# A change to a kernel

A Trainium2 kernel in raw Bass. Each change is traced through the code before it is run; then its result is given, and at the end why.

## The inputs

From the reference program:

~~~python
kernel_name = 'mk_seq_postln_d1_jaxref_r8_e687d2'
_drawn_inputs = setup_inputs
def setup_inputs(seed: int=0):
    np.random.seed(seed)
    _w = jnp.asarray
    def _L0_attn_setup():
        import jax, jax.numpy as jnp
        import numpy as np
        DIM = 128
        HEADS = 16
        HEAD_DIM = DIM // HEADS
        FEAT = 32
        B, N = (4, 512)
        def _elu1(x):
            return jnp.where(x > 0, x + 1.0, jnp.exp(x))
        key = jax.random.key(seed)
        k_x, k_qkv, k_proj, k_wo, k_bo = jax.random.split(key, 5)
        x = jax.random.normal(k_x, (B, N, DIM), dtype=jnp.float32)
        w_qkv = jax.random.normal(k_qkv, (DIM, 3 * DIM), dtype=jnp.float32) * (1.0 / np.sqrt(DIM))
        proj_matrix = jax.random.normal(k_proj, (HEADS, HEAD_DIM, FEAT), dtype=jnp.float32) * (1.0 / np.sqrt(HEAD_DIM))
        w_out = jax.random.normal(k_wo, (DIM, DIM), dtype=jnp.float32) * (1.0 / np.sqrt(DIM))
        b_out = jax.random.normal(k_bo, (DIM,), dtype=jnp.float32) * 0.01
        return {'x': x, 'w_qkv': w_qkv, 'proj_matrix': proj_matrix, 'w_out': w_out, 'b_out': b_out}
    _L0_attn_in = _L0_attn_setup()
    def _L0_ffn_setup():
        import jax, jax.numpy as jnp
        import numpy as np
        B, S, H, F, E = (4, 256, 128, 512, 8)
        key = jax.random.key(seed)
        ks = jax.random.split(key, 8)
        s = 1.0 / np.sqrt(H)
        sf = 1.0 / np.sqrt(F)
        return {'x': jax.random.normal(ks[0], (B, S, H), jnp.float32), 'wr': jax.random.uniform(ks[1], (H, E), jnp.float32, -s, s), 'br': jax.random.uniform(ks[2], (E,), jnp.float32, -s, s), 'w1': jax.random.uniform(ks[3], (E, H, F), jnp.float32, -s, s), 'b1': jax.random.uniform(ks[4], (E, F), jnp.float32, -s, s), 'w2': jax.random.uniform(ks[5], (E, F, H), jnp.float32, -sf, sf), 'b2': jax.random.uniform(ks[6], (E, H), jnp.float32, -sf, sf)}
    _L0_ffn_in = _L0_ffn_setup()
    _d = {'L0_attn_x': _L0_attn_in['x'], 'L0_attn_w_qkv': _L0_attn_in['w_qkv'], 'L0_attn_proj_matrix': _L0_attn_in['proj_matrix'], 'L0_attn_w_out': _L0_attn_in['w_out'], 'L0_attn_b_out': _L0_attn_in['b_out'], 'L0_ffn_wr': _L0_ffn_in['wr'], 'L0_ffn_br': _L0_ffn_in['br'], 'L0_ffn_w1': _L0_ffn_in['w1'], 'L0_ffn_b1': _L0_ffn_in['b1'], 'L0_ffn_w2': _L0_ffn_in['w2'], 'L0_ffn_b2': _L0_ffn_in['b2']}
    _x0 = _d['L0_attn_x']
    _d['L0_attn_x'] = jax.random.normal(jax.random.fold_in(jax.random.key(seed), 1), (4, 1024, 128), dtype=_x0.dtype)
    del _x0
    return _d
def setup_inputs(seed=0):
    import zlib
    import numpy as np
    out = dict(_drawn_inputs(seed))
    spreads = {}
    factors = {'L0_ffn_b1': 3.144}
    for name, (base, spread) in spreads.items():
        noise = np.random.default_rng([zlib.crc32(name.encode()), seed]).standard_normal(out[name].shape)
        drawn = base * np.exp(spread * noise) if base else spread * noise
        out[name] = jnp.asarray(drawn.astype(out[name].dtype))
    for name, factor in factors.items():
        out[name] = (out[name] * factor).astype(out[name].dtype)
    return out
~~~

## The kernel

This version passes the check below. Parts that the changes do not touch are left out, as marked.

~~~python
from contextlib import ExitStack
import concourse.bass as bass
from concourse import mybir
F32 = mybir.dt.float32
F32R = mybir.dt.float32r
BF16 = mybir.dt.bfloat16
I32 = mybir.dt.int32
ALU = mybir.AluOpType
ACT = mybir.ActivationFunctionType
AX = mybir.AxisListType
ENG = mybir.EngineType
P = 128
LN_EPS = 1e-5
DEN_EPS = 1e-8
def build(nc, x, w_qkv, proj, w_out, b_out, wr, br, w1, b1, w2, b2, out):
    B, N, D = x.shape
    H, HD, F = proj.shape
    E, _, FF = w1.shape
    T = B * N // P
    TB = N // P
    GT = 4
    G = T // GT
# ... lines 23 to 25 left out
    CD = HC * HD
    FC = FF // P
    NT = T + E - 1
    CAP = B * N + P
    RW = D + 4
# ... lines 31 to 35 left out
    sorted_rows = nc.dram_tensor("sorted_rows", [E * CAP, RW], F32, kind="Internal").ap()
    ctx = ExitStack()
    with ctx:
        def sb(name, shape, dt=F32):
            return ctx.enter_context(nc.sbuf_tensor(name, shape, dt))
        def sem(name):
            return ctx.enter_context(nc.semaphore(name))
        pair = [ctx.enter_context(nc.psum_tensor(f"pair{i}", [P, 1024], F32)) for i in range(3)]
        bank = [pair[i // 2][:, (i % 2) * 512:(i % 2 + 1) * 512] for i in range(6)]
        bank += [ctx.enter_context(nc.psum_tensor(f"bank{i}", [P, 512], F32)) for i in range(6, 8)]
        ident = sb("ident", [P, P])
        before = sb("before", [P, P], BF16)
# ... lines 48 to 70 left out
        WB = 6
# ... lines 72 to 78 left out
        region_up = sb("region_up", [P, E])
# ... lines 80 to 90 left out
        XR = 4
# ... lines 92 to 96 left out
        res = sb("res", [P, 2, GT, D])
# ... lines 98 to 100 left out
        rstd = sb("rstd", [P, 2, GT])
        shift = sb("shift", [P, 2, GT])
        x1 = sb("x1", [P, XR, GT, RW])
# ... lines 104 to 111 left out
        next_row = sb("next_row", [P, E])
        row_of = sb("row_of", [P, GT, E])
        row_pick = sb("row_pick", [P, GT, E])
        dest = sb("dest", [P, XR, GT], I32)
        used_i = sb("used_i", [1, E], I32)
        tiles_i = sb("tiles_i", [1, E], I32)
        tiles_f = sb("tiles_f", [1, E])
        ones_e = sb("ones_e", [1, E])
        first_tiles = sb("first_tiles", [1, E])
        left = sb("left", [1, E])
        kept = sb("kept", [1, E - 1])
        base = sb("base", [1, 1])
        tiles_end = sb("tiles_end", [1, E + 1])
        jump = sb("jump", [1, E - 1])
        tile_no = sb("tile_no", [1, NT])
        past = sb("past", [1, NT, E - 1])
        past_jump = sb("past_jump", [1, NT, E - 1])
        t_expert = sb("t_expert", [1, NT])
        t_jump = sb("t_jump", [1, NT])
        t_row = sb("t_row", [1, NT])
        row_tab = sb("row_tab", [1, NT], I32)
        w_tab = sb("w_tab", [1, NT], I32)
        e_tab = sb("e_tab", [1, NT], I32)
        PR = 8
        PC = 3
        NPF = E * CAP // (P * PR * PC)
        assert NPF * P * PR * PC == E * CAP
# ... lines 139 to 141 left out
        xs_more = x_all[:, :, :].rearrange("p t d -> p (t d)")[:, 0:(NT - XS) * RW].rearrange("p (t w) -> p t w", w=RW)
        xsT = sb("xsT", [P, 2, P])
        stats3 = sb("stats3", [P, 6])
        mv3 = sb("mv3", [P, NT, 2])
        ve3 = sb("ve3", [P, NT])
        rstd3 = sb("rstd3", [P, NT])
# ... lines 148 to 212 left out
        x1_ready = sem("x1_ready")
# ... lines 214 to 221 left out
        row_ready = sem("row_ready")
        pick_ready = sem("pick_ready")
        next_ready = sem("next_ready")
        dest_ready = sem("dest_ready")
        scattered = [sem(f"scattered{i}") for i in range(XR)]
        tab_step = sem("tab_step")
# ... lines 228 to 246 left out
        def offset(eng, kind, table, t, most, first=TAB_A):
            if t == 0:
                eng.wait_ge(tab_step, first)
            if t == NA:
                eng.wait_ge(tab_step, TAB_A + TAB_B)
            return nc.values_load(table[0:1, t:t + 1], engines=(kind,), min_val=0, max_val=most,
                                  skip_runtime_bounds_check_because="made on the chip from counts that add up")
        def product(out, weights, moving, spans, start=True):
            for w, m in ((0, 0), (0, 1), (1, 0)):
                for to, of in spans:
                    last = nc.tensor.matmul(out[:, to], weights[:, w, :], moving[:, m, of], start=(start and w + m == 0), stop=(w == 1))
            return last
# ... lines 259 to 268 left out
        kv_bank, xT_bank = bank[6], bank[7]
        def kvT_pair(b):
            return ((b + 1) * TB + 4) % 3 if b < B - 1 else 2
        kexp = qexp
        hT = qfeat[:, 0, 2:4, :]
        q_bank = [bank[7], bank[0], bank[1], bank[2]]
        num_bank, den_bank = bank[3], bank[6]
        o_tiles = pair[2][:, :].rearrange("p (a f) -> p a f", a=2)[:, :, 0:2 * (D + E)].rearrange("p a (i f) -> p a i f", i=2)
        def rank_slots(g):
            return bank[5 if g < G - 3 else 7][:, 384:384 + (GT + 1) * E]
        xs_bank, h_bank, y_bank = bank[0], [bank[1], bank[2]], [bank[3], bank[6], bank[4], bank[5]]
        GA = 5
        NA = -((E * (P - 1) - GA * GT * P) // P)
# ... lines 282 to 288 stand in the diff
        @block.sync
        def _(sp):
            def load_x(g):
                sp.dma_start(x_all[:, g * GT:(g + 1) * GT, :], x_groups[g]).then_inc(x_loaded[g], 16)
            sp.dma_start(wqkv_sb[:, :], w_qkv).then_inc(w_in, 16)
            sp.dma_start(proj_sb[:, :], proj.rearrange("h d f -> (h d) f")).then_inc(proj_in, 16)
            sp.dma_start(wr_sb[:, :], wr).then_inc(wr_in, 16)
            load_x(0)
            sp.dma_start(wout_sb[:, 0:D], w_out).then_inc(wout_in, 16)
            sp.dma_start(bout_col[:, :], b_out.rearrange("(d a) -> d a", a=1)).then_inc(wout_in, 16)
            sp.dma_start(b1_rows[:, :], b1.rearrange("e (c p) -> (e c) p", p=P)).then_inc(b1_in, 16)
            load_x(1)
# ... lines 301 to 314 left out
            sp.dma_start(w2_parts[:, :, FF:FF + D], b2.unsqueeze(0).to_broadcast([P, E, D])).then_inc(ffn_in, 16)
            w1_pieces = w1.rearrange("e h (c d) -> (e h c) d", d=P)
            def load_rows(t):
                reach(sp, xs_turned, t - XS + 1)
                at = offset(sp, ENG.SP, row_tab, t, E * CAP - P)
                sp.dma_start(row_slot(t), sorted_rows[bass.ds(at, P), :]).then_inc(xs_loaded[t % XS], 16)
            def load_weights(t):
                reach(sp, hid_pre, t - WB + 1)
                at = offset(sp, ENG.SP, e_tab, t, (E - 1) * FF, TAB_E)
                sp.dma_start(w1_slot[:, t % WB, :], w1_pieces[bass.ds(at, FF), :].rearrange("(p c) d -> p (c d)", c=FC)
                             ).then_inc(w1_loaded[t % WB], 16)
            for t in range(4):
# ... lines 327 to 335 stand in the diff
            for i in range(XR):
                sp.wait_ge(scattered[i], 16 * GT * G // XR)
            sp.wait_ge(res_ready, G)
            for t in range(NA, NT):
                load_rows(t)
                if t + 2 < NT:
                    load_weights(t + 2)
            sp.wait_ge(stored, 16 * NT)
        @block.gpsimd
        def _(pool):
            g_ = nc.gpsimd
# ... lines 347 to 355 left out
            g_.affine_select(out=ident[:, :], in_=ident[:, :], compare_op=ALU.is_equal, fill=0.0, base=0,
                             pattern=[[-1, P]], channel_multiplier=1).then_inc(ident_ready, 1)
            g_.affine_select(out=head_mask[:, :], in_=head_mask[:, :], compare_op=ALU.is_ge, fill=0.0, base=0,
# ... lines 359 to 362 left out
            g_.affine_select(out=head_mask[:, :], in_=head_mask[:, :], compare_op=ALU.is_ge, fill=0.0, base=HD - 1,
# ... lines 364 to 368 left out
            g_.memset(ones_e[:, :], 1.0)
            g_.memset(tiles_end[:, :], 0.0)
            pool.wait_ge(zeroed, 6)
            g_.memset(same_tile[:, :, 0:1], 0.0)
            g_.affine_select(out=before[:, :], in_=before[:, :], compare_op=ALU.is_gt, fill=0.0, base=0,
                             pattern=[[1, P]], channel_multiplier=-1)
            g_.affine_select(out=block_mask[:, :], in_=block_mask[:, :], compare_op=ALU.is_ge, fill=0.0, base=0,
                             pattern=[[0, 2 * C], [-F, HC], [0, HD]], channel_multiplier=1).then_inc(zeroed, 1)
            pool.wait_ge(zeroed, 7)
            g_.affine_select(out=block_mask[:, :], in_=block_mask[:, :], compare_op=ALU.is_ge, fill=0.0, base=F - 1,
                             pattern=[[0, 2 * C], [F, HC], [0, HD]], channel_multiplier=-1)
            g_.iota(region[:, :], pattern=[[CAP, E]], base=0, channel_multiplier=0, allow_small_or_imprecise_dtypes=True)
            g_.iota(next_row[:, :], pattern=[[CAP, E]], base=0, channel_multiplier=0, allow_small_or_imprecise_dtypes=True)
            g_.iota(tile_no[:, :], pattern=[[1, NT]], base=0, channel_multiplier=0, allow_small_or_imprecise_dtypes=True)
            g_.iota(region_up[:, :], pattern=[[CAP, E]], base=1 - P, channel_multiplier=0,
# ... lines 384 to 386 left out
            g_.iota(pad_rows[:, :, D:D + 1].bitcast(I32), pattern=[[0, PR], [0, 1]], base=NO_TOKEN, channel_multiplier=0).then_inc(pads_ready, 1)
            g_.memset(x1[:, :, :, :], 0.0).then_inc(zeroed, 1)
            def residual_base(g):
                tiles = slice(g * GT, (g + 1) * GT)
                pool.wait_ge(x_turned, (g + 1) * GT)
                g_.tensor_tensor(x_all[:, tiles, :], x_all[:, tiles, :],
                                 bout_sb[:, :].unsqueeze(1).to_broadcast([P, GT, D]), ALU.add).then_inc(xb_done, 1)
            def score_base(g):
# ... lines 395 to 398 left out
                g_.tensor_tensor(x_score[:, tiles, :], vals[:, at:at + GT, D:D + E],
                                 bout_score[:, :].unsqueeze(1).to_broadcast([P, GT, E]), ALU.add).then_inc(xw_ready, 1)
            def inverse_deviation(g):
                par = g % 2
                pool.wait_ge(ve_ready, g + 1)
                reach(pool, x1_ready, g - 1)
                g_.tensor_tensor(rstd[:, par, :], var_eps[:, par, :], minus_half[:, :], ALU.pow).then_inc(rstd_ready, 1)
            def token_numbers(g):
                ring = g % XR
                if g == 0:
                    pool.wait_ge(zeroed, 9)
                if g >= XR:
                    pool.wait_ge(scattered[ring], 16 * GT * (g // XR))
                g_.iota(x1[:, ring, :, D:D + 1].bitcast(I32), pattern=[[P, GT], [0, 1]], base=g * GT * P,
                        channel_multiplier=1).then_inc(number_ready, 1)
            def scatter(g, tiles):
                ring = g % XR
                pool.wait_ge(dest_ready, g + 1)
                pool.wait_ge(x1_ready, g + 1)
# ... lines 418 to 420 left out
                for i in tiles:
                    g_.indirect_dma_start(out=sorted_rows, out_offset=bass.IndirectOffsetOnAxis(ap=dest[:, ring, i:i + 1], axis=0),
                                          in_=x1[:, ring, i, :], in_offset=None).then_inc(scattered[ring], 16)
# ... lines 424 to 441 left out
            def pair_sum(u):
# ... lines 443 to 446 left out
                g_.tensor_tensor(ksum[:, n % 2, :], kfeat[:, at, :], kfeat[:, at + 1, :], ALU.add).then_inc(ksum_ready, 1)
# ... lines 448 to 476 left out
        def _(pe):
            mm = nc.tensor.matmul
            def keep_awake(n):
                for _ in range(n):
                    mm(bank[5][:, :], ones_bf[:, :], share[:, :].to_broadcast([P, 512]), start=True, stop=True)
# ... lines 482 to 485 left out
            for i in range(2):
                nc.tensor.transpose(bank[0][:, i * P:(i + 1) * P], wqkv_sb[:, i * D:(i + 1) * D], ident[:, :]).then_inc(w_turned, 1)
# ... lines 488 to 492 left out
            feature_weights(1, bank[2][:, :])
            pe.wait_ge(wr_in, 16)
            mm(bank[3][:, 0:E], mean_of[:, :], wr_sb[:, :], start=True, stop=True).then_inc(wr_mean, 1)
# ... lines 496 to 514 left out
            def add_to(a, weights, feats, start, stop):
                for k in range(C):
                    heads = slice(k * CD, (k + 1) * CD)
                    last = mm(kv_bank[heads, a * P:(a + 1) * P], weights(heads), feats[:, k * P:(k + 1) * P],
                              start=start, stop=stop, skip_group_check=True)
                return last
# ... lines 521 to 533 left out
            def turn_kv(b):
                pe.wait_ge(kvT_kept, b + 1)
                pe.wait_ge(k_done, min((b + 1) * TB + 2, T))
                for a in range(2):
                    last = nc.tensor.transpose(kvT_part[kvT_pair(b)][:, a * P:(a + 1) * P], kvT[:, a * P:(a + 1) * P], ident[:, :])
                last.then_inc(kvT_turned, 1)
            def other_weights():
                feature_weights(0, bank[5][:, :])
                pe.wait_ge(wout_in, 16 * 2)
                nc.tensor.transpose(bank[4][:, 0:P], wout_sb[:, 0:D], ident[:, :]).then_inc(wout_turned, 1)
                pe.wait_ge(b1_in, 16)
                nc.tensor.transpose(bank[6][:, 0:E * FC], b1_rows[:, :], ident[0:E * FC, 0:E * FC]).then_inc(b1_turned, 1)
            def score_weights():
                pe.wait_ge(woutT_ready, 1)
                pe.wait_ge(wr_mid_ready, 1)
                mm(bank[4][:, P:P + E], woutT[:, :], wr_mid[:, :], start=True, stop=True)
                mm(bank[4][:, P + E:P + 2 * E], bout_col[:, :].to_broadcast([P, P]), wr_mid[:, :], start=True, stop=True).then_inc(wout_pre, 1)
# ... lines 551 to 583 left out
            def attend(g):
# ... lines 585 to 588 left out
                for a in range(2):
                    for k in range(C):
                        heads = slice(k * CD, (k + 1) * CD)
                        at = (b * 2 + a) * D + k * CD
                        last = mm((den_bank, num_bank)[a == 0][heads, :], kv_diag[:, at:at + CD], qfeat[:, g % 2, k, :],
                                  start=True, stop=True, skip_group_check=True)
                last.then_inc(attn_pre, 1)
            def stay_awake(n, out):
                for _ in range(n):
                    mm(out, ones_bf[:, :], share[:, :].to_broadcast([P, 512]), start=True, stop=True)
            def project(g):
# ... lines 600 to 602 left out
                for i in range(GT):
                    last = mm(o_tiles[:, i // 2, i % 2, :], attnT[:, g % 2, i * P:(i + 1) * P], wout_sb[:, :],
                              start=True, stop=True)
                last.then_inc(out_pre, 1)
            def ranks(g):
                pe.wait_ge(onehot_ready, g + 1)
                reach(pe, next_ready, g)
                reach(pe, row_ready, g)
                if g < G - 3:
                    pe.wait_ge(mid_ready, g + 2)
                mm(rank_slots(g), before[:, :], onehot[:, :, :].rearrange("p i e -> p (i e)"), start=True, stop=False)
                for i in range(GT):
                    last = mm(rank_slots(g)[:, (i + 1) * E:(GT + 1) * E], ones_bf[:, :],
                              onehot[:, i:i + 1, :].to_broadcast([P, GT - i, E]), start=False, stop=(i == GT - 1))
                last.then_inc(rank_pre, 1)
            def group_step(s):
# ... lines 619 to 628 left out
                if 0 <= s - 3 < G:
                    ranks(s - 3)
            w_at = {}
            def weights_of(t):
                w_at[t] = offset(pe, ENG.PE, w_tab, t, (E - 1) * WX)
                if t == 0:
                    pe.wait_ge(ffn_in, 16 * (FC + 1))
            def turn(t):
                pe.wait_ge(xs_loaded[t % XS], 16 * (t // XS + 1))
                reach(pe, xsT_ready, t)
                nc.tensor.transpose(xs_bank[:, 0:P], row_slot(t)[:, 0:D], ident[:, :]).then_inc(xs_turned, 1)
            def up(t):
                pe.wait_ge(xsT_ready, t + 1)
                pe.wait_ge(w1_loaded[t % WB], 16 * (t // WB + 1))
                reach(pe, hT_ready, FC * (t - 1))
                for k in range(FC):
                    last = mm(h_bank[t % 2][:, k * P:(k + 1) * P], w1_slot[:, t % WB, k * P:(k + 1) * P], xsT[:, t % 2, :],
                              start=True, stop=True)
                last.then_inc(hid_pre, 1)
            def down(t):
                if t == 0:
                    pe.wait_ge(attnT_ready, G)
                if t == 2:
                    pe.wait_ge(res_ready, G)
                    pe.wait_ge(mid_ready, G)
                reach(pe, yx_ready, t - 3)
                for k in range(FC):
                    pe.wait_ge(hT_ready, FC * t + k + 1)
                    last = mm(y_bank[t % 4][:, 0:D], hT[:, t % 2, k * P:(k + 1) * P],
                              w2_sb[:, bass.ds(w_at[t] + k * D, D)], start=(k == 0), stop=(k == FC - 1))
                last.then_inc(y_pre, 1)
            def tile_step(s):
                if s + 2 < NT:
                    turn(s + 2)
                    weights_of(s + 2)
                if s + 1 < NT:
                    up(s + 1)
                down(s)
            for s in range(G):
                group_step(s)
            pe.wait_ge(q_done, C * (G - 1) + 2)
            stay_awake(12, bank[0])
            project(G - 2)
            attend(G - 1)
# ... lines 673 to 688 stand in the diff
                tile_step(s)
        @block.scalar
        def _(act):
            a_ = nc.scalar
            a_.preload_act_table_set("natural_log_exp_and_others")
            act.wait_ge(w_turned, 2)
            a_.copy(wT[:, :, :].rearrange("p a b -> p (a b)"), bank[0][:, 0:2 * P]).then_inc(w_turn_kept, 1)
            act.wait_ge(ident_ready, 1)
            a_.copy(wkv_part[:, 0, NF:NF + D], wqkv_sb[:, 2 * D:3 * D]).then_inc(w_high, 1)
            def high_weights(part, of):
                a_.copy(part[:, 0, 0:NF], of).then_inc(w_high, 1)
            act.wait_ge(w_feat_pre, 1)
            high_weights(wkv_part, bank[2][:, :])
            def keep_xT(g):
                act.wait_ge(x_turned, (g + 1) * GT)
                a_.copy(xT_all[:, 0, g * 512:(g + 1) * 512], xT_bank[:, :]).then_inc(xT_high, 1)
            def exp_keys(t):
# ... lines 706 to 708 left out
                if t % 2:
                    a_.activation(e, keys[t % 3], ACT.Relu, bias=zero[:, :], scale=-1.0).then_inc(k_neg, 1)
                    act.wait_ge(k_neg, t // 2 + 1)
                    a_.activation(kexp[:, t % 3, :], kexp[:, t % 3, :], ACT.Exp, bias=zero[:, :], scale=-1.0).then_inc(k_exp, 1)
                else:
                    a_.activation(e, keys[t % 3], ACT.Exp).then_inc(k_exp, 1)
            def keep_values(t):
# ... lines 716 to 718 left out
                a_.copy(vals[:, t % VB, :], values[t % 3]).then_inc(v_ready, 1)
            def keep_kvT(b):
                act.wait_ge(kv_added, (b + 1) * TB)
                reach(act, kvT_turned, b)
                a_.copy(kvT[:, :], kv_bank[:, 0:2 * P]).then_inc(kvT_kept, 1)
            def exp_q(g, k):
# ... lines 725 to 729 left out
                a_.activation(qexp[:, (n + 2) % QB, :], q_bank[n % QB][:, :], ACT.Exp, bias=minus_one[:, :]).then_inc(q_exp, 1)
            keep_xT(0)
            act.wait_ge(w_feat_pre, 2)
            high_weights(wq_part, bank[5][:, :])
            act.wait_ge(wout_turned, 1)
            a_.copy(woutT[:, :], bank[4][:, 0:P]).then_inc(woutT_ready, 1)
# ... lines 736 to 738 left out
                    exp_q(0, 1)
                if u > UB and u % UB == 1:
                    keep_kvT(u // UB - 1)
                if 0 <= u < UT:
                    for t in (2 * u, 2 * u + 1):
                        exp_keys(t)
                        keep_values(t)
                if u % 2 == 0 and u // 2 + 1 < G:
                    keep_xT(u // 2 + 1)
            def inverse(g):
                act.wait_ge(attn_pre, g + 1)
                reach(act, rden_ready, g - 1)
# ... lines 751 to 767 stand in the diff
                    exp_q(s, 1)
                if s < G:
                    exp_q(s, 2)
                if 0 <= s - 3 < G:
                    layer_norm(s - 3)
                if 0 <= s - 1 < G:
                    inverse(s - 1)
                if s < G:
                    exp_q(s, 3)
            w_at = {}
            def keep_rows(t):
                act.wait_ge(xs_turned, t + 1)
                reach(act, hid_pre, t - 1)
                a_.copy(xsT[:, t % 2, :], xs_bank[:, 0:P]).then_inc(xsT_ready, 1)
                w_at[t] = offset(act, ENG.Activation, w_tab, t, (E - 1) * WX)
            def gelu(t):
# ... lines 784 to 788 left out
                for k in range(FC):
                    a_.activation(hT[:, t % 2, k * P:(k + 1) * P], h_bank[t % 2][:, k * P:(k + 1) * P], ACT.Gelu,
                                  bias=w2_sb[:, bass.ds(w_at[t] + (FF + D + k), 1)]).then_inc(hT_ready, 1)
            def tile_step(s):
                if s + 2 < NT:
                    keep_rows(s + 2)
                if s + 1 < NT:
                    gelu(s + 1)
            for s in range(G):
                group_step(s)
            layer_norm(G - 3)
            inverse(G - 1)
            a_.preload_act_table_set("gelu_and_others")
            layer_norm(G - 2)
# ... lines 803 to 812 stand in the diff
            v = nc.vector
            dve.wait_ge(mask_ready, 1)
            dve.wait_ge(proj_in, 16)
            v.tensor_tensor(proj_diag[:, :, :], proj_sb[:, :].unsqueeze(1).to_broadcast([P, H, F]),
                            head_mask[:, :].unsqueeze(2).to_broadcast([P, H, F]), ALU.mult).then_inc(proj_ready, 1)
            dve.wait_ge(w_high, 1)
            v.tensor_tensor(wkv_part[:, 1, NF:NF + D], wqkv_sb[:, 2 * D:3 * D], wkv_part[:, 0, NF:NF + D].bitcast(F32),
                            ALU.subtract).then_inc(w_low, 1)
            def low_weights(part, of):
                v.tensor_tensor(part[:, 1, 0:NF], of, part[:, 0, 0:NF].bitcast(F32), ALU.subtract).then_inc(w_low, 1)
            dve.wait_ge(w_high, 2)
            low_weights(wkv_part, bank[2][:, :])
            dve.wait_ge(wr_mean, 1)
            v.tensor_tensor(wr_mid[:, :], wr_sb[:, :], bank[3][:, 0:E], ALU.subtract).then_inc(wr_mid_ready, 1)
# ... lines 827 to 829 left out
            v.tensor_tensor(wkv_part[:, 1, NF + D:NF + D + E], wr_mid[:, :], wkv_part[:, 0, NF + D:NF + D + E].bitcast(F32),
                            ALU.subtract).then_inc(wr_low, 1)
            def low_part(g):
                cols = slice(g * 512, (g + 1) * 512)
                dve.wait_ge(xT_high, g + 1)
                v.tensor_tensor(xT_all[:, 1, cols], xT_bank[:, :], xT_all[:, 0, cols].bitcast(F32),
                                ALU.subtract).then_inc(xT_low, 1)
            def features(t):
# ... lines 838 to 849 left out
                if t % 2:
                    v.scalar_tensor_tensor(f, k, 0.0, e, ALU.max, ALU.add).then_inc(k_done, 1)
                else:
                    v.scalar_tensor_tensor(f, k, 1.0, e, ALU.add, ALU.max).then_inc(k_done, 1)
            def keep_kv(b):
                dve.wait_ge(kvT_turned, b + 1)
                v.tensor_tensor(kv_diag[:, b * 2 * D:(b + 1) * 2 * D], kvT_part[kvT_pair(b)], block_mask[:, :],
                                ALU.mult).then_inc(kv_kept, 1)
            low_part(0)
            dve.wait_ge(w_high, 3)
            low_weights(wq_part, bank[5][:, :])
            dve.wait_ge(b1_turned, 1)
            v.tensor_copy(w2_parts[:, :, FF + D:WX], bank[6][:, 0:E * FC].rearrange("p (e c) -> p e c", e=E)).then_inc(b1_ready, 1)
            dve.wait_ge(wout_pre, 1)
            v.tensor_copy(wout_sb[:, D:D + E], bank[4][:, P:P + E]).then_inc(wout_ready, 1)
            v.tensor_copy(bout_score[:, :], bank[4][:, P + E:P + 2 * E]).then_inc(wout_ready, 1)
# ... lines 866 to 882 left out
            def newton_first(g):
                dve.wait_ge(inv_ready, g + 1)
                v.scalar_tensor_tensor(newton[:, :], den_bank[:, :], DEN_EPS, den_inv[:, g % 2, :],
                                       ALU.add, ALU.mult).then_inc(newton_ready, 1)
            def newton_second(g):
                dve.wait_ge(newton_ready, g + 1)
                v.scalar_tensor_tensor(newton[:, :], newton[:, :], 2.0, den_inv[:, g % 2, :],
                                       ALU.subtract, ALU.mult).then_inc(rden_ready, 1)
            def normalise(g):
                dve.wait_ge(rden_ready, g + 1)
                reach(dve, out_pre, g - 1)
                v.scalar_tensor_tensor(attnT[:, g % 2, :], num_bank[:, :], -1.0, newton[:, :],
                                       ALU.mult, ALU.mult).then_inc(attnT_ready, 1)
            def add_x(g):
                dve.wait_ge(out_pre, g + 1)
                dve.wait_ge(xb_done, g + 1)
                reach(dve, x1_ready, g - 1)
                v.tensor_tensor(res[:, g % 2, :, :].rearrange("p (a i) d -> p a i d", a=2), o_tiles[:, :, :, 0:D],
                                x_all[:, g * GT:(g + 1) * GT, :].rearrange("p (a i) d -> p a i d", a=2), ALU.add).then_inc(res_ready, 1)
            def add_x_score(g):
                dve.wait_ge(xw_ready, g + 1)
                v.tensor_tensor(mid_score[:, g % 2, :, :].rearrange("p (a i) d -> p a i d", a=2), o_tiles[:, :, :, D:D + E],
                                x_score[:, g * GT:(g + 1) * GT, :].rearrange("p (a i) d -> p a i d", a=2),
                                ALU.add).then_inc(mid_ready, 1)
            def statistics(g, i):
                dve.wait_ge(res_ready, g + 1)
                v.bn_stats(stats[:, i, :], res[:, g % 2, i, :]).then_inc(stats_ready, 1)
# ... lines 910 to 912 left out
            def add_epsilon(g):
                dve.wait_ge(mv_ready, GT * (g + 1))
                v.tensor_scalar(var_eps[:, g % 2, :], mean_var[:, g % 2, :, 1], LN_EPS, None, ALU.add).then_inc(ve_ready, 1)
            def shift_of(g):
                par = g % 2
                dve.wait_ge(rstd_ready, g + 1)
                reach(dve, x1_ready, g - 1)
                v.scalar_tensor_tensor(shift[:, par, :], mean_var[:, par, :, 0], -1.0, rstd[:, par, :],
                                       ALU.mult, ALU.mult).then_inc(shift_ready, 1)
            def scale_scores(g):
                par = g % 2
                dve.wait_ge(rstd_ready, g + 1)
                dve.wait_ge(mid_ready, g + 1)
                v.tensor_tensor(scaled[:, :, :], mid_score[:, par, :, :], rstd[:, par, :].unsqueeze(2).to_broadcast([P, GT, E]),
                                ALU.mult).then_inc(scaled_ready, 1)
            def bias_scores(g):
                dve.wait_ge(scaled_ready, g + 1)
                v.tensor_tensor(score[:, :, :], scaled[:, :, :],
                                br_sb[:, :].unsqueeze(1).to_broadcast([P, GT, E]), ALU.add).then_inc(score_ready, 1)
# ... lines 932 to 934 left out
            def is_best(g):
                dve.wait_ge(top_ready, g + 1)
                v.tensor_tensor(is_top[:, :, :], score[:, :, :], top[:, :].unsqueeze(2).to_broadcast([P, GT, E]),
                                ALU.is_equal).then_inc(is_top_ready, 1)
            def count_best(g):
                dve.wait_ge(is_top_ready, g + 1)
                v.tensor_tensor_scan(tops_so_far[:, :, :].rearrange("p i e -> p (i e)"),
                                     same_tile[:, :, :].rearrange("p i e -> p (i e)"),
                                     is_top[:, :, :].rearrange("p i e -> p (i e)"), 0.0, ALU.mult, ALU.add).then_inc(tops_counted, 1)
            def choose(g):
                dve.wait_ge(tops_counted, g + 1)
                reach(dve, rank_pre, g)
                v.scalar_tensor_tensor(onehot[:, 0:GT, :], tops_so_far[:, :, :], 1.0, is_top[:, :, :],
                                       ALU.is_equal, ALU.mult).then_inc(onehot_ready, 1)
            def counts(g):
                return rank_slots(g).rearrange("p (i e) -> p i e", e=E)
            def row_numbers(g):
                dve.wait_ge(rank_pre, g + 1)
                reach(dve, next_ready, g)
                v.tensor_tensor(row_of[:, :, :], counts(g)[:, 0:GT, :], next_row[:, :].unsqueeze(1).to_broadcast([P, GT, E]),
                                ALU.add).then_inc(row_ready, 1)
            def next_rows(g):
                dve.wait_ge(row_ready, g + 1)
                v.tensor_tensor(next_row[:, :], counts(g)[:, GT, :], next_row[:, :], ALU.add).then_inc(next_ready, 1)
            def pick_rows(g):
                v.tensor_tensor(row_pick[:, :, :], row_of[:, :, :], onehot[:, 0:GT, :], ALU.mult).then_inc(pick_ready, 1)
            def rows(g):
                ring = g % XR
                dve.wait_ge(pick_ready, g + 1)
                if g >= XR:
                    dve.wait_ge(scattered[ring], 16 * GT * (g // XR))
                with nc.allow_low_precision(reason="row numbers are exact integers"):
                    v.tensor_reduce(dest[:, ring, :], row_pick[:, :, :], AX.X, ALU.add).then_inc(dest_ready, 1)
            def group_step(s):
# ... lines 969 to 997 left out
                if route:
                    is_best(s - 3)
                if attn:
                    add_x(s - 2)
                if route:
                    count_best(s - 3)
# ... lines 1004 to 1006 left out
                if route:
                    choose(s - 3)
# ... lines 1009 to 1015 left out
            def tab():
                if done[0]:
                    dve.wait_ge(tab_step, done[0])
                done[0] += 1
                return v
            def used_rows(start):
                tab().tensor_tensor(used_i[:, :], next_row[0:1, :], start[0:1, :], ALU.subtract).then_inc(tab_step, 1)
            def used_tiles():
                tab().tensor_scalar(tiles_i[:, :], used_i[:, :], P.bit_length() - 1, None, ALU.arith_shift_right).then_inc(tab_step, 1)
            def tiles_as_floats():
                tab().tensor_copy(tiles_f[:, :], tiles_i[:, :]).then_inc(tab_step, 1)
            def ends_passed(tiles, n):
                tab().tensor_tensor(past[:, tiles, :], tile_no[:, tiles].unsqueeze(2).to_broadcast([1, n, E - 1]),
                                    tiles_end[:, 1:E].unsqueeze(1).to_broadcast([1, n, E - 1]), ALU.is_ge).then_inc(tab_step, 1)
            def experts_of(tiles):
                tab().tensor_reduce(t_expert[:, tiles], past[:, tiles, :], AX.X, ALU.add).then_inc(tab_step, 1)
            def jumps_of(tiles, n):
                tab().tensor_tensor(past_jump[:, tiles, :], past[:, tiles, :],
                                    jump[:, :].unsqueeze(1).to_broadcast([1, n, E - 1]), ALU.mult).then_inc(tab_step, 1)
            def sum_jumps(tiles):
                tab().tensor_reduce(t_jump[:, tiles], past_jump[:, tiles, :], AX.X, ALU.add).then_inc(tab_step, 1)
            def first_weights_of(tiles):
                tab().tensor_scalar(e_tab[:, tiles], t_expert[:, tiles], float(FF), None, ALU.mult).then_inc(tab_step, 1)
            def offsets_of(tiles):
                tab().tensor_scalar(w_tab[:, tiles], t_expert[:, tiles], float(WX), None, ALU.mult).then_inc(tab_step, 1)
            w_at = {}
            def add_row(t):
                row = row_slot(t)[:, 0:D]
                dve.wait_ge(y_pre, t + 1)
                v.tensor_tensor(row, y_bank[t % 4][:, 0:D], row, ALU.add).then_inc(yx_ready, 1)
            def add_bias(t):
                row = row_slot(t)[:, 0:D]
                dve.wait_ge(yx_ready, t + 1)
                v.tensor_tensor(row, row, w2_sb[:, bass.ds(w_at[t] + FF, D)], ALU.add).then_inc(res3_ready, 1)
            def row_statistics(t):
                dve.wait_ge(res3_ready, t + 1)
                v.bn_stats(stats3[:, :], row_slot(t)[:, 0:D]).then_inc(stats3_ready, 1)
            def row_moments(t):
                dve.wait_ge(stats3_ready, t + 1)
                v.bn_aggr(mv3[:, t, :], stats3[:, :]).then_inc(mv3_ready, 1)
            def add_row_epsilon(t):
                tiles = BATCHES[LAST_OF[t]]
                at = slice(tiles[0], t + 1)
                dve.wait_ge(mv3_ready, t + 1)
                v.tensor_scalar(ve3[:, at], mv3[:, at, 1], LN_EPS, None, ALU.add).then_inc(ve3_ready, 1)
            def normalise_tile(t, j):
                row = row_slot(t)[:, 0:D]
                dve.wait_ge(rstd3_ready, j + 1)
                v.tensor_scalar(row, row, mv3[:, t, 0:1], rstd3[:, t:t + 1], ALU.subtract, ALU.mult).then_inc(y_ready, 1)
            def normalise_tiles(s):
                if s in NORMALISED_IN:
                    for t in BATCHES[NORMALISED_IN[s]]:
                        normalise_tile(t, NORMALISED_IN[s])
            def weights_of(t):
                if t == 0:
                    dve.wait_ge(ffn_in, 16 * (FC + 1))
                if t < NT:
                    w_at[t] = offset(dve, ENG.DVE, w_tab, t, (E - 1) * WX)
            def tile_step(s):
                weights_of(s + 2)
                if s < NT:
                    add_row(s)
                    add_bias(s)
                    row_statistics(s)
                    row_moments(s)
                    if s in LAST_OF:
                        add_row_epsilon(s)
                normalise_tiles(s)
            for s in range(G):
                group_step(s)
            first, rest = slice(0, NA), slice(NA, NT)
# ... lines 1087 to 1093 left out
            used_rows(region)
# ... lines 1095 to 1097 left out
            tiles_as_floats()
            scale_scores(5)
            tab().tensor_tensor_scan(tiles_end[:, 1:E + 1], ones_e[:, :], tiles_f[:, :], 0.0, ALU.mult, ALU.add).then_inc(tab_step, 1)
            bias_scores(5)
            tab().tensor_scalar(tiles_end[:, :], tiles_end[:, :], float(NA), None, ALU.min).then_inc(tab_step, 1)
            best_score(5)
            ends_passed(first, NA)
            is_best(5)
            experts_of(first)
            count_best(5)
            first_weights_of(first)
            assert done[0] == TAB_E
            choose(5)
            tab().tensor_tensor(first_tiles[:, :], tiles_end[:, 1:E + 1], tiles_end[:, 0:E], ALU.subtract).then_inc(tab_step, 1)
            add_x(6)
            tab().tensor_scalar(jump[:, :], first_tiles[:, 0:E - 1], -float(P), float(CAP), ALU.mult, ALU.add).then_inc(tab_step, 1)
            add_x_score(6)
            jumps_of(first, NA)
            statistics(6, 0)
            sum_jumps(first)
            statistics(6, 1)
            tab().scalar_tensor_tensor(row_tab[:, first], tile_no[:, first], float(P), t_jump[:, first], ALU.mult, ALU.add
                                       ).then_inc(tab_step, 1)
# ... lines 1121 to 1135 left out
            weights_of(0)
# ... lines 1137 to 1141 left out
            statistics(7, 0)
            is_best(6)
            statistics(7, 1)
            count_best(6)
            statistics(7, 2)
            choose(6)
            statistics(7, 3)
            for i in range(GT):
                moments(7, i)
            add_epsilon(7)
            weights_of(1)
            row_numbers(6)
# ... lines 1154 to 1221 stand in the diff
_OUTS = [((4, 1024, 128), 'float32')]
def kernel(**inputs):
    import numpy as _np
    import concourse.bacc as _bacc
    from concourse import mybir as _mybir
    from concourse.bass_utils import run_bass_kernel_spmd as _run
    nc = _bacc.Bacc("TRN2", target_bir_lowering=False, num_devices=1)
    arrays, args = {}, []
    for name in _INS:
        a = _np.ascontiguousarray(inputs[name])
        arrays[f"in_{name}_dram"] = a
        args.append(nc.dram_tensor(f"in_{name}_dram", a.shape, _mybir.dt.from_np(a.dtype), kind="ExternalInput").ap())
# ... lines 1234 to 1240 left out
~~~

## The check

Each version is built for the chip and then run in the instruction-level simulator with its race detector on. The run must end, and the outputs must be finite and agree with the reference within bounds. A version can fail by a data race, a semaphore race, a deadlock, NaN or inf, wrong values, a read of memory that it has not written, or a refusal by the build. The simulator fills memory that was never written with NaN and refuses most reads of bytes that still belong to an earlier tile.

## Change 1, to the kernel above

~~~diff
--- before.py
+++ after.py
@@ -282,7 +282,7 @@
         assert XS == NA < NT and (NT - XS) * RW <= T * D
         BATCHES = [range(i, i + 4) for i in range(0, 20, 4)] + [range(i, i + 3) for i in range(20, 29, 3)] + [range(i, i + 2) for i in range(29, NT, 2)]
         LAST_OF = {tiles[-1]: j for j, tiles in enumerate(BATCHES)}
-        NORMALISED_IN = {8: 0, 11: 1, 14: 2, 17: 3, 20: 4, 23: 5, 26: 6, 29: 7, 31: 8, 33: 9, 35: 10, 37: 11, 39: 12}
+        NORMALISED_IN = {5: 0, 9: 1, 13: 2, 16: 3, 20: 4, 23: 5, 26: 6, 29: 7, 31: 8, 33: 9, 35: 10, 37: 11, 39: 12}
         def row_slot(t):
             return xs[:, t, :] if t < XS else xs_more[:, t - XS, :]
         block = ctx.enter_context(nc.Block())
@@ -327,9 +327,13 @@
                 load_weights(t)
             for i in range(XR):
                 sp.wait_ge(scattered[i], 16 * GT * len(range(i, GA, XR)))
-            for t in range(NA):
+            for t in range(6):
                 load_rows(t)
-                if 4 <= t + 2 < NA:
+            for t in range(4, 8):
+                load_weights(t)
+            for t in range(6, NA):
+                load_rows(t)
+                if t + 2 < NA:
                     load_weights(t + 2)
             for t in (NA, NA + 1):
                 load_weights(t)
@@ -673,16 +677,20 @@
             ranks(G - 3)
             stay_awake(12, bank[2])
             project(G - 1)
-            stay_awake(4, bank[2])
+            stay_awake(6, bank[2])
             ranks(G - 2)
+            stay_awake(3, bank[2])
             turn(0)
             weights_of(0)
             up(0)
             turn(1)
             weights_of(1)
-            tile_step(0)
+            ranks(G - 1)
+            turn(2)
+            weights_of(2)
+            up(1)
+            down(0)
             tile_step(1)
-            ranks(G - 1)
             tile_step(2)
             tile_step(3)
             for s in range(4, NT):
@@ -751,17 +759,14 @@
                 a_.activation(den_inv[:, g % 2, :], den_bank[:, :], ACT.Ln, bias=den_eps[:, :]).then_inc(log_ready, 1)
                 act.wait_ge(log_ready, g + 1)
                 a_.activation(den_inv[:, g % 2, :], den_inv[:, g % 2, :], ACT.Exp, bias=zero[:, :], scale=-1.0).then_inc(inv_ready, 1)
-            def norm_tile(g, i):
+            def layer_norm(g):
                 par = g % 2
                 act.wait_ge(shift_ready, g + 1)
                 act.wait_ge(number_ready, g + 1)
-                last = a_.activation(x1[:, g % XR, i, 0:D], res[:, par, i, :], ACT.Identity,
-                                     bias=shift[:, par, i:i + 1], scale=rstd[:, par, i:i + 1])
-                if i == GT - 1:
-                    last.then_inc(x1_ready, 1)
-            def layer_norm(g):
                 for i in range(GT):
-                    norm_tile(g, i)
+                    last = a_.activation(x1[:, g % XR, i, 0:D], res[:, par, i, :], ACT.Identity,
+                                         bias=shift[:, par, i:i + 1], scale=rstd[:, par, i:i + 1])
+                last.then_inc(x1_ready, 1)
             def group_step(s):
                 if 0 < s < G:
                     exp_q(s, 0)
@@ -803,10 +808,8 @@
             keep_rows(0)
             gelu(0)
             keep_rows(1)
-            for s in range(GT):
-                tile_step(s)
-                norm_tile(G - 1, s)
-            for s in range(GT, NT):
+            layer_norm(G - 1)
+            for s in range(NT):
                 tile_step(s)
         @block.vector
         def _(dve):
@@ -1154,68 +1157,52 @@
             next_rows(6)
             pick_rows(6)
             rows(6)
-            add_row(0)
             shift_of(7)
-            add_bias(0)
             scale_scores(7)
-            row_statistics(0)
             bias_scores(7)
-            row_moments(0)
             best_score(7)
+            is_best(7)
+            count_best(7)
+            choose(7)
             weights_of(2)
-            is_best(7)
-            add_row(1)
-            count_best(7)
-            add_bias(1)
-            choose(7)
-            row_statistics(1)
-            row_moments(1)
-            weights_of(3)
-            add_row(2)
             row_numbers(7)
-            add_bias(2)
             next_rows(7)
             pick_rows(7)
-            row_statistics(2)
+            used_rows(region_up)
             rows(7)
-            used_rows(region_up)
-            row_moments(2)
             used_tiles()
+            weights_of(3)
+            tiles_as_floats()
+            add_row(0)
+            tab().tensor_tensor(left[:, :], tiles_f[:, :], first_tiles[:, :], ALU.subtract).then_inc(tab_step, 1)
+            add_bias(0)
+            tab().tensor_tensor_scan(tiles_end[:, 1:E + 1], ones_e[:, :], left[:, :], float(NA), ALU.mult, ALU.add).then_inc(tab_step, 1)
+            row_statistics(0)
+            tab().tensor_tensor(kept[:, :], tiles_f[:, 0:E - 1], first_tiles[:, 1:E], ALU.subtract).then_inc(tab_step, 1)
+            row_moments(0)
+            tab().tensor_scalar(jump[:, :], kept[:, :], -float(P), float(CAP), ALU.mult, ALU.add).then_inc(tab_step, 1)
+            add_row(1)
+            ends_passed(rest, NT - NA)
+            add_bias(1)
+            jumps_of(rest, NT - NA)
+            row_statistics(1)
+            sum_jumps(rest)
+            row_moments(1)
+            tab().tensor_scalar(base[:, :], first_tiles[:, 0:1], -float(NA), float(P), ALU.add, ALU.mult).then_inc(tab_step, 1)
             weights_of(4)
-            tiles_as_floats()
-            add_row(3)
-            tab().tensor_tensor(left[:, :], tiles_f[:, :], first_tiles[:, :], ALU.subtract).then_inc(tab_step, 1)
-            add_bias(3)
-            tab().tensor_tensor_scan(tiles_end[:, 1:E + 1], ones_e[:, :], left[:, :], float(NA), ALU.mult, ALU.add).then_inc(tab_step, 1)
-            row_statistics(3)
-            tab().tensor_tensor(kept[:, :], tiles_f[:, 0:E - 1], first_tiles[:, 1:E], ALU.subtract).then_inc(tab_step, 1)
-            row_moments(3)
-            tab().tensor_scalar(jump[:, :], kept[:, :], -float(P), float(CAP), ALU.mult, ALU.add).then_inc(tab_step, 1)
-            add_row_epsilon(3)
-            ends_passed(rest, NT - NA)
-            weights_of(5)
-            jumps_of(rest, NT - NA)
-            add_row(4)
-            sum_jumps(rest)
-            add_bias(4)
-            tab().tensor_scalar(base[:, :], first_tiles[:, 0:1], -float(NA), float(P), ALU.add, ALU.mult).then_inc(tab_step, 1)
-            row_statistics(4)
             tab().scalar_tensor_tensor(t_row[:, rest], tile_no[:, rest], float(P), t_jump[:, rest], ALU.mult, ALU.add
                                        ).then_inc(tab_step, 1)
-            row_moments(4)
+            add_row(2)
             tab().tensor_scalar(row_tab[:, rest], t_row[:, rest], base[:, :], next_row[0:1, E - 1:E], ALU.add, ALU.min
                                 ).then_inc(tab_step, 1)
-            weights_of(6)
+            add_bias(2)
             experts_of(rest)
-            add_row(5)
+            row_statistics(2)
             first_weights_of(rest)
-            add_bias(5)
+            row_moments(2)
             offsets_of(rest)
             assert done[0] == TAB_A + TAB_B
-            row_statistics(5)
-            row_moments(5)
-            weights_of(7)
-            for s in range(6, NT + 1):
+            for s in range(3, NT + 1):
                 tile_step(s)
 _INS = ['L0_attn_x', 'L0_attn_w_qkv', 'L0_attn_proj_matrix', 'L0_attn_w_out', 'L0_attn_b_out', 'L0_ffn_wr',
         'L0_ffn_br', 'L0_ffn_w1', 'L0_ffn_b1', 'L0_ffn_w2', 'L0_ffn_b2']
~~~

### Trace

1. Hunks in order.
 - `NORMALISED_IN`: keys 8, 11, 14, 17 become 5, 9, 13, 16 (DVE waits on `rstd3_ready`).
 - SP: `load_rows` 0..5, `load_weights` 4..7, then the rest (`xs_loaded`, `w1_loaded`).
 - PE: more `stay_awake` on bank[2]; `ranks(G - 1)` (bank[7]) moves ahead of `turn(2)`, `up(1)`, `down(0)`.
 - ACT: `norm_tile` is folded back into `layer_norm`.
 - ACT: `layer_norm(G - 1)` runs before the tile loop.
 - DVE: routing of group 7 first, tile rows 0..2 among the table steps, loop from 3; `used_rows(region_up)` now precedes `rows(7)`.

2. Batches. NT = 32 + 8 - 1 = 39. Batches are 0-3, 4-7, 8-11, 12-15, 16-19, three of three tiles, then 29-30 to 37-38: 13 in all. Last tiles 3, 7, 11, 15 precede the new keys 5, 9, 13, 16. The loop `for s in range(3, NT + 1)` reaches 5 through 39, and `tile_step(3)` itself runs `add_row_epsilon(3)` because 3 is in `LAST_OF`. No batch is lost or taken before its statistics. The rows do not share slots: `row_slot` has one slot per tile. Closed by those keys.

3. SP loop. NA = -((1016 - 2560) // 128) = 13. Weights before the loop cover 0..3, the new loop 4..7, then t = 6..10 gives 8..12, and `for t in (NA, NA + 1)` gives 13 and 14. Each is loaded once. `load_weights(6)` waits `hid_pre` >= 1 and `load_weights(7)` >= 2. Can PE reach `up(1)` without rows that SP still holds back? PE first needs rows 0, 1 and 2 (`turn(2)`), and rows 0..5 are issued already; weights 0 and 1 are too. At t = 6, `load_weights(8)` waits `hid_pre` 3, from `up(2)` in `tile_step(1)`, which needs row 3 through `turn(3)`. At t = 10, `load_weights(12)` waits 7, from `up(6)` in `tile_step(5)`, whose `turn(7)` has its rows at SP trip 7. The last trip, row 12, is only wanted in `tile_step(10)`. No cycle here.

4. PE order. `ranks(7)` waits `onehot_ready` 8, `next_ready` 7 and `row_ready` 7. DVE gives the last two in `row_numbers(6)` and `next_rows(6)`, and `choose(7)` gives the first. `choose(7)` wants `rank_pre` 7, from `ranks(6)`, earlier on PE. `row_numbers(7)` wants `rank_pre` 8, and DVE takes `add_row(0)` only after it, so PE must not need a `yx_ready` before `ranks(7)`: `reach(pe, yx_ready, t - 3)` sits in `down`, which comes later. Bank[7] still holds counts of group 6 only until `next_ready` 7, so its overwrite is ordered. Banks 3, 6, 4, 5 of `y_bank` keep their waits `attnT_ready` G, `res_ready` G and `mid_ready` G. The added matmuls into bank[2] precede `up(1)`, which writes the same bank on the same engine; the Trainium skill states that matmuls complete in program order. Its readers in the query phase are ahead of the first `stay_awake(12, bank[2])` already, whose cover lies in the query waits.

5. ACT. `keep_rows(0)`, `gelu(0)`, `keep_rows(1)`, then `layer_norm(7)`, waiting `shift_ready` 8 and `number_ready` 8. `shift_of(7)` now comes right after `rows(6)` on DVE and waits `rstd_ready` 8; Pool's `inverse_deviation(7)` wants `x1_ready` 6, already given by `layer_norm(5)`. `number_ready` 8 wants ring 3's first scatter, which also clears the write of `x1`. The needs of PE's `up(1)` and `down(0)`, `xsT_ready` 2 and `hT_ready`, precede `layer_norm(7)`. `turn(3)` needs `xsT_ready` 3, after it. No circle. `x1_ready` is still incremented once per group, after the last of the in-order activations.

6. DVE table counts. `tab()` steps after `used_rows(region_up)`: the same sixteen as before, in the same order, so `done[0] == TAB_A + TAB_B` holds. `weights_of` is called 0, 1, 2, 3, 4, then s + 2 = 5 at s = 3: each index once, each before its `add_bias`. Four offsets are alive at most (0..3), instead of about three.

7. DVE tile rows. `row_statistics(1)` overwrites `stats3` after `row_moments(0)` read it; it waits `res3_ready` 2, given by `add_bias(1)`, issued after that reader. `row_statistics(2)` is alike. `choose(7)` overwrites `onehot` that `pick_rows(6)` read; it waits `tops_counted` 8, from an op issued later. `row_numbers(7)` overwrites `row_of` behind `rank_pre` 8, which rests on that `choose`. Ordered.

8. `used_rows(region_up)`. The new sequence is `row_numbers(7)`, `next_rows(7)`, `pick_rows(7)`, `used_rows(region_up)`, `rows(7)`. The write is `v.tensor_tensor(next_row[:, :], counts(g)[:, GT, :], next_row[:, :], ALU.add).then_inc(next_ready, 1)`, and the read is `used_i[:, :], next_row[0:1, :], start[0:1, :]`. Which wait stands between them?
 `pick_rows` has no wait. `tab()` waits only `tab_step` at `done[0]`, the value left by the first half of the tables, whose increments came from ops well before `next_rows(7)`. So nothing waits for `next_ready` 8.

9. How was it covered before? `rows(7)` stood in front: `dve.wait_ge(pick_ready, g + 1)`, with `pick_rows(7)` issued after `next_rows(7)`, so its completion on this strict FIFO engine implied the earlier one. That wait now comes one instruction after the read it covered. No other wait lies between; `weights_of(3)` is later still.

10. Is program order enough on Vector? The Trainium skill says the drain after a Vector op does not make a same-engine read-after-write safe and that a semaphore is needed; it also reports that one intervening DVE op removed the stale read in its measurements. `pick_rows(7)` is such an op, so silicon might return the right bytes. A measured gap is not an ordering, though, and a race detector that goes by semaphores has none to follow. The printed kernel treats such pairs so: `row_numbers` has `reach(dve, next_ready, g)` for this very buffer, and the table chain waits at each step. The race covers 8 floats on partition 0; a stale read would leave group 7's rows out of the tile counts.

11. Other reads of `next_row`: the `row_tab` step for `rest` reads `next_row[0:1, E - 1:E]` after `rows(7)` and its `pick_ready` wait, so it is ordered. `rows(7)` writes `dest` ring 3 behind `scattered[3]`, as its own line waits. Pool's lines for the row deviations and the stores are left out; the DVE order gives each batch its `ve3_ready` before waiting `rstd3_ready`.

12. Weighing. Deadlock, double loads, bank conflicts and counts closed in steps 2 to 7. What stays open is the read of `next_row` by `used_rows(region_up)` with no semaphore behind `next_rows(7)`. It is present on each schedule as a missing order, though the values may come out right. The doubt is whether the detector accepts a Vector pair with one instruction between. The forecast is a reported data race on `next_row`.

Verdict before the run: it fails with a data race (chance of passing: 27 in 100).

### Result

The version failed with a data race.

~~~text
RaceCondition: Single-core race (core 0)
READ(next_row) without proper synchronization with prior op WRITE(next_row) which is DVE instruction #314, but this READ is only synchronized with DVE instructions through #313.
Prior Instruction I-6608 : DVE TensorTensor wait:S[row_ready]>=8 out=[dt.float32@next_row_set:[[8, 128], [1, 8]]] in=[dt.float32@bank7_set+416:[[512, 128], [1, 8]], dt.float32@next_row_set:[[8, 128], [1, 8]]] op=AluOpType.add  update:S[next_ready]++1
Current Instruction I-6611 : DVE TensorTensor wait:S[tab_step]>=14 out=[dt.int32@used_i_set:[[8, 1], [1, 8]]] in=[dt.float32@next_row_set:[[8, 1], [1, 8]], dt.float32@region_up_set:[[8, 1], [1, 8]]] op=AluOpType.subtract  update:S[tab_step]++1
~~~

## Trying a fix

Steps 8 to 10 found it. WRITE #314, I-6608, is `next_rows(7)`; I-6611 is `used_rows(region_up)`, waiting only `tab_step` 14. `row_ready` 8 orders Vector through #313, `row_numbers(7)`. The read needs `next_ready` 8; waiting there keeps the change's order.

~~~diff
--- before.py
+++ after.py
@@ -1169,4 +1169,5 @@
             next_rows(7)
             pick_rows(7)
+            dve.wait_ge(next_ready, G)
             used_rows(region_up)
             rows(7)
~~~

`next_rows` runs once per group, so `next_ready` reaches 8 = G with `next_rows(7)`, which Vector has already issued: the wait orders the read and cannot close a cycle. No count of `tab_step` changes, and `rows(7)` keeps its `pick_ready` wait before the later `row_tab` read. The remaining risk is a fault that this early race hid in the reordered tile loops or in the Pool lines left out. Chance of passing: 88 in 100.

The patched version passed the check.

The run confirms that a wait for `next_ready` at G in front of `used_rows(region_up)` satisfies the check, and that no further fault showed; the patched version was not run on a chip. The patch cures the fault and keeps the change's order. It gives up only the freedom to issue this read before `next_rows(7)` completes. `rows(7)` put back before the read would also supply the order. The change's other hunks passed only together.

## Why change 1 failed

The Trainium skill's Vector page says that the drain after a Vector op does not make a same-engine read-after-write safe, and the deciding rule is the race detector's: such a pair on Vector needs a wait or an explicit drain that covers the write. Before the change, the `pick_ready` wait in `rows(7)` supplied it, because `pick_rows(7)` is issued after the write on a strict FIFO engine. Harm on a chip is not settled: that page measured stale reads between consecutive ops and none with one op between, and without a semaphore this pair would rest on such a measurement.

The trace in hindsight. Steps 8 and 9 decided it, and they hold. Step 12 left open whether the detector accepts a pair with one instruction between; the result shows that it does not accept this one. Step 6 miscounts: fifteen `tab()` steps come after `used_rows(region_up)`, and sixteen only with that step included; the steps and their order are unchanged, so its conclusion on `done[0]` holds. Step 4's cover for the earlier readers of bank[2] rested on left-out lines, and step 11 could not check the Pool lines that it names as left out. The patched version's pass agrees with the deadlock, double-load and count checks of steps 2 to 7, whose lines it keeps.

To carry over. When a Vector instruction with a wait is moved past another that reads a buffer written just before, check whether that wait was the reader's only cover, since an unrelated step semaphore and one instruction between do not order the pair for the race detector.
